# A change to a kernel

A Trainium2 kernel in raw Bass for eight cores. Each change is traced through the code before it is run; then its result is given, and at the end why.

## The inputs

From the reference program:

~~~python
kernel_name = 'mk_seq_postln_d1_jaxref_1024_e2a92d'
~~~

The reference program's inputs, by name, type and shape, before any split over the cores:

~~~text
L0_attn_x: float32 [1, 16384, 1024]
L0_attn_time_mix_k: float32 [1, 1, 1024]
L0_attn_time_mix_v: float32 [1, 1, 1024]
L0_attn_time_mix_r: float32 [1, 1, 1024]
L0_attn_time_decay: float32 [16, 64]
L0_attn_time_first: float32 [16, 64]
L0_attn_Wk: float32 [1024, 1024]
L0_attn_Wv: float32 [1024, 1024]
L0_attn_Wr: float32 [1024, 1024]
L0_attn_Wo: float32 [1024, 1024]
L0_attn_ln_g: float32 [1024]
L0_attn_ln_b: float32 [1024]
L0_ffn_gate_w: float32 [8, 1024]
L0_ffn_w_up: float32 [8, 2048, 1024]
L0_ffn_w_down: float32 [8, 1024, 2048]
L0_ffn_expert_bias: float32 [8]
~~~

## The kernel

This version passes the check below. Parts that the changes do not touch are left out, as marked.

~~~python
import contextlib
import numpy as np
import concourse.bass as bass
import concourse.mybir as mybir
from concourse.bass_utils import run_bass_kernel_spmd
F32 = mybir.dt.float32
BF16 = mybir.dt.bfloat16
I32 = mybir.dt.int32
U8 = mybir.dt.uint8
AF = mybir.ActivationFunctionType
ALU = mybir.AluOpType
AX = mybir.AxisListType
NCORES = 8
C = 1024
KC = 8
TC = 2048
WARM = 512
TT = 512
NT = 1 + TC // TT
NE = 8
HID = 2048
HC = HID // 128
LN_EPS = 1e-5
NEG = -1e30
NSUB = TC // 128
# ... lines 26 to 31 stand in the diff
ORDER = [0] + [u for i in range(1, SPLIT) for u in (i, SPLIT + i - 1)]
NLIST = len(ORDER)
assert sorted(ORDER) == list(range(NPAIR))
FIRST = [2 * _n for _n in range(NLIST + 1)]
SET = [int(u >= SPLIT) for u in ORDER]
TURN = [u - SPLIT * int(u >= SPLIT) for u in ORDER]
CST = {}
# ... lines 39 to 45 stand in the diff
CSTW = _n
class Signal:
    def __init__(self, sem, known):
        self.sem = sem
# ... lines 50 to 52 left out
    def up(self, *event, step=1):
        self.n += step
        self.found[event] = self.n
        return self.sem, step
    def at(self, *event):
# ... lines 58 to 73 stand in the diff
    xr_d = nc.dram_tensor("xr", [TC, C], F32, kind="ExternalInput").ap()
    wk_d = nc.dram_tensor("wk", [128, KC * C], F32, kind="ExternalInput").ap()
    wv_d = nc.dram_tensor("wv", [128, KC * C], F32, kind="ExternalInput").ap()
    wr_d = nc.dram_tensor("wr", [128, KC * C], F32, kind="ExternalInput").ap()
    wo_d = nc.dram_tensor("wo", [128, KC * C], F32, kind="ExternalInput").ap()
    wx_d = nc.dram_tensor("wx", [NE * 16 * 128, QE // 4], F32, kind="ExternalInput").ap()
# ... lines 80 to 86 stand in the diff
    with st:
        def sb(name, shape, dt):
            return st.enter_context(nc.sbuf_tensor(name, shape, dt))
        W8 = sb("W8", [128, NSLOT * QE * 2], U8)
        XTN = KC * (TT + 1)
        F8 = sb("F8", [128, 4 * XTN + 6 * 8192 + 4096], U8)
        CONST = sb("CONST", [128, CSTW], F32)
# ... lines 94 to 96 left out
        SMALL = sb("SMALL", [128, 96], F32)
        MASK1 = sb("MASK1", [128, NSUB * NE], BF16)
        MASK2 = sb("MASK2", [128, NSUB * NE], BF16)
        PRE = sb("PRE", [128, 32], BF16)
        CUM = sb("CUM", [128, NE], BF16)
# ... lines 102 to 109 stand in the diff
        WW2 = sb("WW2", [128, NSUB], F32)
        RT = sb("RT", [128, 320], F32)
        EX = sb("EX", [128, 112], F32)
# ... lines 113 to 120 stand in the diff
            return CONST[:, lo + a:(hi if b is None else lo + b)]
        TRI = CONSTB[:, 0:128]
        ONEB = CONSTB[:, 128:256]
        IDB = CONSTB[:, 256:384]
        IDF = c("ident")
        SL = 2 * QE
        SLOT = [W8[:, i * SL:(i + 1) * SL].bitcast(BF16) for i in range(NSLOT)]
        WKT, WVT, WRT, WOT = [w.rearrange("p (k m) -> p k m", k=KC) for w in SLOT[0:4]]
        O = W8[:, 4 * SL:4 * SL + 8192].bitcast(BF16).rearrange("p (k t) -> p k t", k=KC)
        OSQ = W8[:, 4 * SL + 8192:5 * SL].bitcast(BF16).rearrange("p (k t) -> p k t", k=KC)
        ACCG = W8[:, 4 * SL:4 * SL + 4096].bitcast(F32)
        ACCB = W8[:, 4 * SL + 4096:4 * SL + 8192].bitcast(F32)
        MEANW = W8[:, 4 * SL + 8192:4 * SL + 12288].bitcast(F32)
        ONES = W8[:, 4 * SL + 12288:4 * SL + 12800].bitcast(F32)
# ... lines 135 to 140 stand in the diff
        XT = F8[:, 0:4 * XTN].bitcast(F32).rearrange("p (k t) -> p k t", k=KC)
        MK, MV, MR = [[F8[:, 4 * XTN + (2 * i + b) * 8192:4 * XTN + (2 * i + b + 1) * 8192].bitcast(BF16)
# ... lines 143 to 156 stand in the diff
        PB = [p.bitcast(BF16) for p in P]
        sg = {s: Signal(st.enter_context(nc.semaphore(s)), known and known[s]) for s in SIGNALS}
# ... lines 159 to 165 stand in the diff
            return sg[name].up(*event)
        V, S, T_, G, SY = nc.vector, nc.scalar, nc.tensor, nc.gpsimd, nc.sync
        blk = st.enter_context(nc.Block())
        LAST = NT - 1
        @blk.tensor
        def _(eng):
            def wait(name, *event):
                eng.wait_ge(sg[name].sem, sg[name].at(*event))
            def project(bank, w, x, mc):
                for kc in range(KC):
                    ins = T_.matmul(P[bank], w[:, kc, mc * 128:(mc + 1) * 128], x[:, kc, :],
                                    start=(kc == 0), stop=(kc == KC - 1))
                return ins
            def gate_round(t, m, bank):
                j, half = divmod(m, 2)
                wait("a_x1", t, j)
                for i in range(4):
                    k = half * 4 + i
                    ins = T_.transpose(P[bank][:, i * 128:(i + 1) * 128],
                                       ZX[:, j, k * 128:(k + 1) * 128], IDF)
                ins.then_inc(*up("p_round", t, m))
            def logits(t, j):
                wait("a_gt", t, 2 * j + 1)
                if t > 1 and j == 0:
                    wait("a_score", t - 1)
                    wait("v_dst", t - 1, "d")
                for k in range(KC):
                    ins = T_.matmul(P[7][:, j * 8:(j + 1) * 8], GT[:, k, :],
                                    c("gate", k * 8, k * 8 + 8),
                                    start=(k == 0), stop=(k == KC - 1))
                ins.then_inc(*up("p_logit", t, j))
            def rank(t):
                wait("v_pre", t)
                wait("a_score", t)
# ... lines 200 to 211 stand in the diff
                        wait("a_k", t - 1, KC - 2 + mc)
                    if t > 1 and mc == 0:
                        wait("v_st", t - 1, "mean")
                    project(mc % 2, WKT, MK[b], mc).then_inc(*up("p_k", t, mc))
                    if mc == 0:
                        eng.wait_ge(sem["d_wv"], 16)
# ... lines 218 to 222 left out
                    if t > 1 and mc == 0:
                        wait("v_z", t - 1, 2)
# ... lines 225 to 227 left out
                            eng.wait_ge(sem["d_wr"], 16)
# ... lines 229 to 242 left out
            def stats(t):
# ... lines 244 to 246 left out
                    eng.wait_ge(sem["d_cstb"], 16)
                for j in range(4):
                    for i, src in enumerate((O, OSQ)):
                        for kc in range(KC):
                            ins = T_.matmul(P[0][:, 2 * j + i:2 * j + i + 1],
# ... lines 252 to 254 left out
            def out_proj(t):
                if t == 1:
                    wait("v_wo", KC - 1)
                for j in range(4):
                    if j >= 2:
                        wait("v_z", t, j - 2)
                    for n in range(2):
                        for kc in range(KC):
                            ins = T_.matmul(P[2 + 2 * (j % 2) + n], O[:, kc, j * 128:(j + 1) * 128],
                                            WOT[:, kc, n * 512:(n + 1) * 512],
                                            start=(kc == 0), stop=(kc == KC - 1))
                    ins.then_inc(*up("p_wo", t, j))
            attention(0)
            wait("v_acc", "b", KC - 1)
            wait("v_set", 0)
            for n in range(2):
                T_.matmul(P[4 + n], ONES, ACCG[:, n * 512:(n + 1) * 512], start=True, stop=True)
                ins = T_.matmul(P[6 + n], ONES, ACCB[:, n * 512:(n + 1) * 512],
                                start=True, stop=True)
            ins.then_inc(*up("p_setup"))
            wait("v_wo", KC - 1)
            wait("a_cvec")
            for t in range(1, NT):
                attention(t)
# ... lines 279 to 311 stand in the diff
                q = 4 * SET[n] + quarter
                eng.wait_ge(wsem[q], 64 * (TURN[n] + 1))
                return SLOT[q]
            def up_group(n):
                cols = 256
                wait("a_xt", FIRST[n + 1] - 1)
# ... lines 318 to 329 stand in the diff
                w = weights(n, 2 + half).rearrange("p (k m) -> p k m", k=HC)
                for b in range(2):
                    blk = FIRST[n] + b
# ... lines 333 to 339 stand in the diff
            for blk in range(2):
                rows_t(blk)
            for n in range(NLIST):
                up_group(n)
                for half in range(2):
                    if n + 1 < NLIST:
                        rows_t(FIRST[n + 1] + half)
                    if half == 0:
                        wait("v_h", n, HC - 1)
                    down_half(n, half)
        @blk.vector
        def _(eng):
            def wait(name, *event):
                eng.wait_ge(sg[name].sem, sg[name].at(*event))
# ... lines 354 to 400 left out
                eng.wait_ge(sem["d_wo"], 16)
# ... lines 402 to 429 left out
                V.tensor_tensor(MSQ, MEAN, MEAN, ALU.mult).then_inc(*up("v_st", t, "sq"))
                wait("v_st", t, "sq")
                V.tensor_tensor(VAR, VAR, MSQ, ALU.subtract).then_inc(*up("v_st", t, "var"))
# ... lines 433 to 445 left out
                V.tensor_scalar(mean, s_, 1.0 / C, None, ALU.mult).then_inc(*up("v_ln", t, j, "m"))
                wait("a_sq", t, j)
                wait("v_ln", t, j, "m")
                V.tensor_tensor(sq, mean, mean, ALU.mult).then_inc(*up("v_ln", t, j, "sq"))
# ... lines 450 to 452 left out
                V.tensor_tensor(var, var, sq, ALU.subtract).then_inc(*up("v_ln", t, j, "v"))
# ... lines 454 to 462 left out
            BI, EQ, PR, B2, DD, TM, TN = [RT[:, 32 * i:32 * i + 32] for i in range(1, 8)]
# ... lines 464 to 469 left out
                V.tensor_reduce(M1, by_e(src), AX.X, ALU.max).then_inc(*up("v_mask", t, n, "max"))
# ... lines 471 to 476 left out
                V.tensor_reduce(F1, by_e(PR), AX.X, ALU.max).then_inc(*up("v_mask", t, n, "first"))
# ... lines 478 to 481 left out
            def masks(t):
                q = (t - 1) * 32
                wait("a_score", t)
                V.tensor_tensor(BI, SC, c("eb"), ALU.add).then_inc(*up("v_mask", t, "b"))
                wait("v_mask", t, "b")
                top(t, BI, MASK1[:, q:q + 32], 1)
                V.scalar_tensor_tensor(B2, MASK1[:, q:q + 32], NEG, BI, ALU.mult, ALU.add
                                       ).then_inc(*up("v_mask", t, "b2"))
                wait("v_mask", t, "b2")
                top(t, B2, MASK2[:, q:q + 32], 2)
                if t > 1:
                    wait("p_rank", t - 1)
                V.tensor_tensor(BOTH[:, :], MASK1[:, q:q + 32], MASK2[:, q:q + 32], ALU.add
                                ).then_inc(*up("v_mask", t, "both"))
                V.tensor_copy(PRE[:, 0:8], CUM[:, :]).then_inc(*up("v_mask", t, "p0"))
                wait("v_mask", t, "p0")
                for j in range(1, 5):
                    dst = PRE[:, 8 * j:8 * j + 8] if j < 4 else CUM[:, :]
                    ins = V.tensor_tensor(dst, PRE[:, 8 * j - 8:8 * j], BOTH[:, 8 * j - 8:8 * j],
                                          ALU.add)
                    if j < 4:
                        ins.then_inc(*up("v_mask", t, "p", j))
                        wait("v_mask", t, "p", j)
                    else:
                        ins.then_inc(*up("v_pre", t))
                for i, (m, ww) in enumerate(((MASK1, WW1), (MASK2, WW2))):
                    V.tensor_tensor(TM, m[:, q:q + 32], SC, ALU.mult).then_inc(*up("v_mask", t, "w", i))
                    wait("v_mask", t, "w", i)
                    V.tensor_reduce(ww[:, 4 * t - 4:4 * t], by_e(TM), AX.X, ALU.add
                                    ).then_inc(*up("v_mask", t, "ww", i))
                    wait("v_mask", t, "ww", i)
            def places(t):
                q = (t - 1) * 32
                wait("p_rank", t)
# ... lines 516 to 531 stand in the diff
                mixes(0, kc, "kv")
            wait("a_dec")
            for mc in range(KC):
                chain(0, mc)
            setup()
            for t in range(1, NT):
                for mc in range(KC):
                    chain(t, mc)
# ... lines 540 to 545 stand in the diff
                zed(t, 2)
                norm1b(t, 0)
                norm1(t, 1)
                zed(t, 3)
                norm1b(t, 1)
                norm1(t, 2)
# ... lines 552 to 565 stand in the diff
            K8 = view(RT, 0, [8, 8], [1, 8])
            V.tensor_tensor(K8, view(EX, ROWS, [1, 8], [0, 8]),
                            view(CONST, CST["k256"][0], [0, 8], [1, 8]), ALU.is_gt
                            ).then_inc(*up("v_tab", "over"))
            wait("v_tab", "over")
            V.tensor_reduce(ex(PAIRS), K8, AX.X, ALU.add).then_inc(*up("v_tab", "pairs"))
            wait("v_tab", "pairs")
            V.tensor_tensor(K8, view(EX, PAIRS, [0, 8], [1, 8]),
                            view(CONST, CST["lt"][0], [8, 8], [1, 8]), ALU.mult
                            ).then_inc(*up("v_tab", "lt"))
            wait("v_tab", "lt")
            V.tensor_reduce(ex(BEFORE), K8, AX.X, ALU.add).then_inc(*up("v_tab", "before"))
            wait("v_tab", "before")
            V.tensor_tensor(view(RT, 64, [8, 2], [1, 8]), view(EX, PAIRS, [8, 2], [1, 8]),
                            view(CONST, CST["eq"][0], [0, 2], [1, 8]), ALU.mult
                            ).then_inc(*up("v_tab", "mine"))
            wait("v_tab", "mine")
            V.tensor_reduce(ex(SEL, 2), view(RT, 64, [8, 2], [1, 8]), AX.X, ALU.add
                            ).then_inc(*up("v_tab", "sel"))
            AT, LEFT, PLACE = [ex(SEL + 2 + i, 1) for i in range(3)]
            wait("v_tab", "sel")
            V.scalar_tensor_tensor(LEFT, ex(SEL, 1), -2.0, c("j"), ALU.mult, ALU.add
                                   ).then_inc(*up("v_tab", "left"))
            V.scalar_tensor_tensor(AT, ex(SEL + 1, 1), 2.0, c("j1"), ALU.mult, ALU.add
                                   ).then_inc(*up("v_tab", "at"))
            wait("v_tab", "at")
            V.scalar_tensor_tensor(PLACE, LEFT, 0.0, AT, ALU.is_lt, ALU.mult).then_inc(*up("v_tab", "place"))
# ... lines 593 to 619 stand in the diff
            def tables():
                V.scalar_tensor_tensor(ex(BASE), ex(BEFORE), 256.0, c("e2k"), ALU.mult, ALU.subtract
                                       ).then_inc(*up("v_fin", "base"))
                wait("v_fin", "base")
            def positions(a, m, d, pi):
                V.tensor_tensor(P8, view(m, 0, [8, NSUB], [1, 8]), view(EX, BASE, [0, NSUB], [1, 8]), ALU.mult
                                ).then_inc(*up("v_fin", a, "x"))
                wait("v_fin", a, "x")
                V.tensor_reduce(RT[:, 128:128 + NSUB], P8, AX.X, ALU.add).then_inc(*up("v_fin", a, "base"))
                wait("v_fin", a, "base")
                V.tensor_tensor(pi[:, :], RT[:, 128:128 + NSUB], d[:, :], ALU.add
                                ).then_inc(*up("v_fin", a, "pos"))
                wait("v_fin", a, "pos")
            def squares(n):
# ... lines 634 to 649 stand in the diff
                    rows_out(n, b)
                if n == 4:
                    tables()
                if n == 5:
                    positions("a", MASK1, D1, PI1)
                if n == 10:
                    positions("b", MASK2, D2, PI2)
                if n == 15:
                    for i, ww in enumerate((WW1, WW2)):
# ... lines 659 to 670 stand in the diff
                V.scalar_tensor_tensor(OUT[:, i, :], YA[:, 2 * i + 1, :], WW2[:, i:i + 1], OUT[:, i, :],
                                       ALU.mult, ALU.add, accum_out=col(0, i)
                                       ).then_inc(*up("v_z2", i))
# ... lines 674 to 702 left out
        def _(eng):
            def wait(name, *event):
                eng.wait_ge(sg[name].sem, sg[name].at(*event))
# ... lines 706 to 719 left out
            def gate_copy(t, m, bank):
                half = m % 2
                wait("p_round", t, m)
                if m >= 2:
                    wait("p_logit", t, m // 2 - 1)
                elif t > 1:
                    wait("p_logit", t - 1, 3)
                S.activation(GT[:, 4 * half:4 * half + 4, :].rearrange("p k t -> p (k t)"), P[bank],
                             AF.Copy).then_inc(*up("a_gt", t, m))
# ... lines 729 to 738 left out
                    eng.wait_ge(sem["d_x1"], 16 * 4 * (t - 1))
# ... lines 740 to 750 left out
            eng.wait_ge(sem["d_cst"], 16)
# ... lines 752 to 756 left out
            for t in range(1, NT):
# ... lines 758 to 768 left out
                wait("v_st", t, "var")
                S.activation(STD, VAR, AF.Sqrt).then_inc(*up("a_root", t, "o"))
# ... lines 771 to 773 left out
                square(t, 2)
                normal(t, 1)
                square(t, 3)
# ... lines 777 to 792 stand in the diff
                wait("p_xt", blk)
# ... lines 794 to 800 stand in the diff
            for n in range(NLIST):
                for hb in range(HC):
                    relu(n, hb)
# ... lines 804 to 820 left out
        def _(eng):
            def wait(name, *event):
                eng.wait_ge(sg[name].sem, sg[name].at(*event))
            def delta(t, kc):
                if kc == 0:
                    eng.wait_ge(sem["d_x"], 16 * (t + 1))
# ... lines 827 to 832 left out
                G.tensor_tensor(D[kc % 2], XT[:, kc, 1:TT + 1], XT[:, kc, 0:TT], ALU.subtract
                                ).then_inc(*up("g_d", t, kc))
            def residual(t, j):
                eng.wait_ge(xrsem[j], 16 * t)
# ... lines 837 to 852 stand in the diff
                    m = ORDER.index(ORDER[n] - 1)
                    wait(*(("p_up", m, 7), ("p_up", m, 15), ("p_dn", m, 1, 0), ("p_dn", m, 1, 1))[quarter])
                for k in range(4):
                    col = 16 * ORDER[n] + 4 * quarter + k
                    G.indirect_dma_start(SLOT[q][:, k * 2048:(k + 1) * 2048], None, wx_d,
                                         bass.IndirectOffsetOnAxis(WIDX[:, col:col + 1], 0),
                                         bounds_check=LAST_ROW, oob_is_err=False
                                         ).then_inc(wsem[q], 16)
            def gather(n):
                for b in range(2):
                    blk = FIRST[n] + b
                    if blk >= RING:
                        wait("p_xt", blk - RING)
                    col = 2 * ORDER[n] + b
                    G.indirect_dma_start(XG[:, blk % RING, :], None, x1_d,
# ... lines 868 to 874 stand in the diff
            for kc in range(KC):
                delta(0, kc)
            G.dma_start(WRT, wr_d.rearrange("p (k m) -> p k m", k=KC)).then_inc(sem["d_wr"], 16)
            for kc in range(KC):
                delta(1, kc)
            for t in range(1, NT):
# ... lines 881 to 918 stand in the diff
                                         bass.IndirectOffsetOnAxis(pi[:, i:i + 1], 0)
                                         ).then_inc(tsem[i], 16)
            for i in range(NSUB):
                eng.wait_ge(tsem[i], 32)
        @blk.sync
        def _(eng):
            def wait(name, *event):
                eng.wait_ge(sg[name].sem, sg[name].at(*event))
            def x_load(t):
                SY.dma_start(XT, xt_d[t].rearrange("p (k t) -> p k t", k=KC)).then_inc(sem["d_x"], 16)
# ... lines 929 to 937 stand in the diff
            wait("v_mixk", 1, KC - 1)
            wait("v_mixv", 1, KC - 1)
            wait("v_mixr", 1, KC - 1)
            x_load(2)
            for t in range(1, NT):
                for j in range(4):
                    if t == 1:
                        wait("v_wo", KC - 1)
                    else:
                        wait("p_round", t - 1, 2 * j + 1)
                    r = (t - 1) * TT + j * 128
                    SY.dma_start(ZX[:, j, :], xr_d[r:r + 128, :]).then_inc(xrsem[j], 16)
                if t + 2 < NT:
                    wait("v_mixr", t + 1, KC - 1)
                    x_load(t + 2)
                for j in range(4):
                    wait("a_x1b", t, j)
# ... lines 955 to 976 stand in the diff
    nc, again = build_once(counts)
    assert counts == again
    return nc
# ... lines 980 to 984 left out
def kernel(L0_attn_x, L0_attn_time_mix_k, L0_attn_time_mix_v, L0_attn_time_mix_r,
# ... lines 986 to 989 left out
    def put(name, value):
        lo, hi = CST[name]
        cst[:, lo:hi] = value
# ... lines 993 to 1001 left out
    put("b", vec(L0_attn_ln_b))
    gate = np.asarray(L0_ffn_gate_w, np.float32)
    put("gate", gate.T.reshape(KC, 128, NE).transpose(1, 0, 2).reshape(128, KC * NE))
    put("ident", np.eye(128, dtype=np.float32))
# ... lines 1006 to 1012 stand in the diff
    put("j", np.tile(np.arange(16), NE)[:, None])
    put("j1", 1 + np.tile(np.arange(16), NE)[:, None])
    put("iota1", 1 + np.arange(NBLK)[None, :])
    put("erow", np.repeat(16 * 128 * (1 + np.arange(NE)), 16)[:, None])
# ... lines 1017 to 1025 left out
    up = np.asarray(L0_ffn_w_up, np.float32).transpose(0, 2, 1)
# ... lines 1027 to 1037 left out
    for core in range(NCORES):
        lo = core * TC - (WARM + 1)
        hi = (core + 1) * TC
# ... lines 1041 to 1052 left out
~~~

## The check

Each version is built for the chip and then run in the instruction-level simulator with its race detector on. The run must end, and the outputs must be finite and agree with the reference within bounds. A version can fail by a data race, a semaphore race, a deadlock, NaN or inf, wrong values, a read of memory that it has not written, or a refusal by the build. The simulator fills memory that was never written with NaN and refuses most reads of bytes that still belong to an earlier tile. The race detector takes semaphore waits and drains, with what follows from them, as order. Queue order serves between TensorE's matmuls and transposes, except in the row-tile case below; on another engine it does not order a compute instruction's write after an earlier compute instruction's read, whatever the distance. It also counts as data races, when nothing orders them, two engines on one PSUM bank and 32-partition quadrant, reads included; two matmuls from different row tiles of one tiling mode into one bank and quadrant; and two Pool instructions in which different Q7 cores both read or both write the same 16 partitions, the cores being counted from each operand's start partition. A wait on an engine's compute instruction covers its earlier compute instructions. Most reads of SBUF or PSUM bytes last written under another tensor's name are refused, padding included.

## Change 1, to the kernel above

~~~diff
--- before.py
+++ after.py
@@ -26,6 +26,8 @@
 QE = 8192
 NSLOT = 8
 RING = 8
+NRE = 8
+NYB = 8
 NPAIR = 23
 SPLIT = 12
 NBLK = 2 * NPAIR
@@ -39,7 +41,7 @@
 _n = 0
 for _name, _w in (("tmk", 8), ("tmv", 8), ("tmr", 8), ("td", 8), ("tf", 8), ("g", 8), ("b", 8),
                   ("gate", 64), ("ident", 128), ("eb", 32), ("pri", 32), ("ebase", 32),
-                  ("token", 16), ("k256", 8), ("lt", 64), ("eq", 8), ("j", 1), ("j1", 1),
+                  ("p", 1), ("sub", 16), ("iota", 128), ("k256", 8), ("lt", 64), ("eq", 8), ("j", 1), ("j1", 1),
                   ("iota1", NBLK), ("erow", 128), ("wrow", 16), ("e2k", 8)):
     CST[_name] = (_n, _n + _w)
     _n += _w
@@ -58,16 +60,16 @@
         return self.known[event] if self.known is not None else 1
 def view(t, first, *dims, partitions=128):
     return bass.AP(t, first, [[t.shape[1], partitions], *[list(d) for d in dims]])
-SIGNALS = ("p_k", "p_v", "p_r", "p_stat", "p_wo", "p_round", "p_logit", "p_rank", "p_setup", "p_count",
+SIGNALS = ("p_k", "p_v", "p_r", "p_stat", "p_wo", "p_round", "p_logit", "p_rank", "p_setup", "p_count", "p_tok",
            "p_up", "p_dn", "p_xt",
            "a_dec", "a_k", "a_osq", "a_cvec", "a_sq", "a_root", "a_x1b", "a_x1", "a_gt", "a_score",
            "a_relu", "a_xt", "a_ss", "a_sd", "a_out",
            "v_tm", "v_mixk", "v_mixv", "v_mixr", "v_kv", "v_scan", "v_state", "v_wkv", "v_o", "v_acc",
-           "v_wo", "v_st", "v_z", "v_ln", "v_mask", "v_pre", "v_dst", "v_tab", "v_fin", "v_h", "v_yb",
+           "v_wo", "v_st", "v_z", "v_ln", "v_mask", "v_pre", "v_dst", "v_hot", "v_tok", "v_tab", "v_fin", "v_h", "v_yb",
            "v_z1", "v_z2", "v_nm", "v_set",
-           "g_d", "g_x", "g_one")
-LOADS = ("d_cst", "d_cstb", "d_pad", "d_tok", "d_wk", "d_wv", "d_wr", "d_wo", "d_x", "d_x1", "d_sc",
-         "d_xr0", "d_xr1", "d_xr2", "d_xr3", "d_x1in", "d_out", "d_y0", "d_y1", "d_y2")
+           "g_d", "g_x")
+LOADS = ("d_cst", "d_cstb", "d_pre", "d_wk", "d_wv", "d_wr", "d_wo", "d_x", "d_x1",
+         "d_xr0", "d_xr1", "d_xr2", "d_xr3", "d_x1in", "d_out", "d_y")
 def build_once(known):
     nc = bass.Bass("TRN2", target_bir_lowering=False)
     xt_d = nc.dram_tensor("xt", [NT, 128, KC * (TT + 1)], F32, kind="ExternalInput").ap()
@@ -80,7 +82,6 @@
     cst_d = nc.dram_tensor("cst", [128, CSTW], F32, kind="ExternalInput").ap()
     cstb_d = nc.dram_tensor("cstb", [128, 384], F32, kind="ExternalInput").ap()
     out_d = nc.dram_tensor("out", [TC, C], F32, kind="ExternalOutput").ap()
-    tok_d = nc.dram_tensor("tok", [NE * TC, 1], F32, kind="Internal").ap()
     x1_d = nc.dram_tensor("x1", [TC, C], BF16, kind="Internal").ap()
     y_d = nc.dram_tensor("y", [NBLK * 128, C], BF16, kind="Internal").ap()
     st = contextlib.ExitStack()
@@ -102,8 +103,10 @@
         BOTH = sb("BOTH", [128, 32], BF16)
         D1 = sb("D1", [128, NSUB], F32)
         D2 = sb("D2", [128, NSUB], F32)
-        DI1 = sb("DI1", [128, NSUB], I32)
-        DI2 = sb("DI2", [128, NSUB], I32)
+        LOI = sb("LOI", [128, 16], I32)
+        HILO = sb("HILO", [128, 16], F32)
+        TOKS = sb("TOKS", [128, 256], F32)
+        HIGH = sb("HIGH", [128, 8 * 128], BF16)
         PI1 = sb("PI1", [128, NSUB], I32)
         PI2 = sb("PI2", [128, NSUB], I32)
         WW1 = sb("WW1", [128, NSUB], F32)
@@ -113,8 +116,7 @@
         TOK = sb("TOK", [128, 128], F32)
         ONEHOT = sb("ONEHOT", [128, NBLK], F32)
         IDX = sb("IDX", [128, NBLK], I32)
-        WIDX = sb("WIDX", [128, 16 * NPAIR], I32)
-        GROUP = sb("GROUP", [128, 2 * NPAIR], F32)
+        GROUP = sb("GROUP", [128, 2 * NPAIR + 1], F32)
         LASTS = sb("LASTS", [128, 6 * NSUB], F32)
         def c(name, a=0, b=None):
             lo, hi = CST[name]
@@ -135,6 +137,7 @@
         ZX = W8[:, 5 * SL:6 * SL].bitcast(F32).rearrange("p (j c) -> p j c", j=4)
         X1B = W8[:, 6 * SL:6 * SL + 8192].bitcast(BF16).rearrange("p (n c) -> p n c", n=4)
         GT = W8[:, 6 * SL + 8192:6 * SL + 12288].bitcast(F32).rearrange("p (k t) -> p k t", k=KC)
+        LOW = W8[:, 6 * SL + 12288:7 * SL].bitcast(BF16).rearrange("p (n r) -> p n r", n=8)
         WOS = W8[:, 5 * SL:7 * SL].bitcast(F32).rearrange("p (k m) -> p k m", k=KC)
         KB, KV, A, D = [[W8[:, 7 * SL + 4096 * n + 2048 * i:7 * SL + 4096 * n + 2048 * (i + 1)].bitcast(F32)
                          for i in range(2)] for n in range(4)]
@@ -143,14 +146,16 @@
                        .rearrange("p (k t) -> p k t", k=KC) for b in range(2)] for i in range(3)]
         CV = F8[:, 4 * XTN + 49152:4 * XTN + 53248].bitcast(F32)
         XG = F8[:, 0:16384].bitcast(BF16).rearrange("p (n c) -> p n c", n=RING)
-        XTT = [F8[:, 16384 + 8192 * i:24576 + 8192 * i].bitcast(BF16).rearrange("p (k t) -> p k t", k=KC)
+        XTT = [F8[:, 16384 + 4096 * i:20480 + 4096 * i].bitcast(BF16).rearrange("p (k t) -> p k t", k=KC)
                for i in range(2)]
-        HT = F8[:, 32768:49152].bitcast(BF16).rearrange("p (k t) -> p k t", k=HC)
-        RE = [F8[:, 57344 + 1024 * i:58368 + 1024 * i].bitcast(BF16) for i in range(2)]
-        YB = [F8[:, 59392 + 2048 * i:61440 + 2048 * i].bitcast(BF16) for i in range(3)]
-        JUNK = HT.rearrange("p k t -> p (k t)")
+        HT = [F8[:, 24576 + 8192 * i:32768 + 8192 * i].bitcast(BF16).rearrange("p (k t) -> p k t", k=HC)
+              for i in range(2)]
+        RE = [F8[:, 40960 + 512 * i:41472 + 512 * i].bitcast(BF16) for i in range(NRE)]
+        YB = [F8[:, 45056 + 2048 * i:47104 + 2048 * i].bitcast(BF16) for i in range(NYB)]
+        WIDX = F8[:, 61440:61440 + 64 * NPAIR].bitcast(I32)
+        JUNK = F8[:, 40960:45056].bitcast(BF16)
         YA = W8[:, 4 * SL:8 * SL].bitcast(BF16).rearrange("p (n c) -> p n c", n=2 * NSUB)
-        X1L = F8[:, 0:32768].bitcast(BF16).rearrange("p (n c) -> p n c", n=NSUB)
+        X1L = [F8[:, o:o + 2048].bitcast(BF16) for o in [2048 * i for i in range(12)] + [32768 + 2048 * i for i in range(4)]]
         OUT = W8[:, 0:4 * SL].bitcast(F32).rearrange("p (n c) -> p n c", n=NSUB)
         U = [st.enter_context(nc.psum_tensor(f"U{i}", [128, 1024], F32)) for i in range(4)]
         P = [U[i // 2][:, (i % 2) * 512:(i % 2) * 512 + 512] for i in range(8)]
@@ -159,7 +164,7 @@
         sem = {s: st.enter_context(nc.semaphore(s)) for s in LOADS}
         wsem = [st.enter_context(nc.semaphore(f"w{i}")) for i in range(NSLOT)]
         gsem = [st.enter_context(nc.semaphore(f"rows{s}")) for s in range(RING)]
-        ysem = [sem["d_y0"], sem["d_y1"], sem["d_y2"]]
+        ysem = [st.enter_context(nc.semaphore(f"y{i}")) for i in range(NYB)]
         tsem = [st.enter_context(nc.semaphore(f"ya{i}")) for i in range(NSUB)]
         xrsem = [sem["d_xr0"], sem["d_xr1"], sem["d_xr2"], sem["d_xr3"]]
         def up(name, *event):
@@ -200,12 +205,20 @@
                 T_.matmul(P[7][:, 64:96], TRI, BOTH[:, :], start=True, stop=False)
                 T_.matmul(P[7][:, 64:96], ONEB, PRE[:, :], start=False, stop=True
                           ).then_inc(*up("p_rank", t))
+            def tokens(t):
+                wait("v_hot", t, "s")
+                for i in range(8):
+                    ins = T_.matmul(P[1][:, 0:256], HIGH[:, i * 128:(i + 1) * 128], LOW[:, i, :],
+                                    start=(i == 0), stop=(i == 7))
+                ins.then_inc(*up("p_tok", t))
             def attention(t):
                 b = t % 2
                 for mc in range(KC):
                     if mc == 0:
                         eng.wait_ge(sem["d_wk"], 16)
                         wait("v_mixk", t, KC - 1)
+                    if t > 3 and mc == 1:
+                        wait("v_tok", t - 3)
                     if mc >= 2:
                         wait("a_k", t, mc - 2)
                     elif t > 0:
@@ -279,33 +292,40 @@
                 if t > 1:
                     logits(t - 1, 3)
                 stats(t)
+                if t > 2:
+                    tokens(t - 2)
                 out_proj(t)
             rank(LAST - 1)
             for m in range(8):
-                bank = (0, 1, 6)[m % 3]
+                bank = (0, 2, 6)[m % 3]
                 if m >= 3:
                     wait("a_gt", LAST, m - 3)
+                elif bank == 2:
+                    wait("v_z", LAST, 2)
                 elif bank == 0:
                     wait("v_st", LAST, "mean")
                 gate_round(LAST, m, bank)
                 if m in (3, 5, 7):
                     logits(LAST, m // 2 - 1)
             logits(LAST, 3)
+            tokens(LAST - 1)
             rank(LAST)
             T_.matmul(P[6][:, 0:8], ONEB, CUM[:, :], start=True, stop=True
                       ).then_inc(*up("p_count", 0))
+            wait("v_tok", LAST - 1)
+            tokens(LAST)
             wait("v_tab", "hot")
             T_.matmul(P[6][:, 16:16 + NBLK], c("erow"), ONEHOT[:, :], start=True, stop=True
                       ).then_inc(*up("p_count", 1))
-            eng.wait_ge(sem["d_tok"], 16)
+            wait("v_tab", "tok")
             T_.matmul(P[0][:, 64:64 + NBLK], TOK[:, :], ONEHOT[:, :], start=True, stop=True
                       ).then_inc(*up("p_count", 2))
             def rows_t(blk):
                 eng.wait_ge(gsem[blk % RING], 16 * (blk // RING + 1))
-                if blk >= 2:
-                    wait("a_xt", blk - 2)
+                if blk >= 1:
+                    wait("a_xt", blk - 1)
                 for k in range(KC):
-                    ins = T_.transpose(PB[2 + blk % 2][:, k * 128:(k + 1) * 128],
+                    ins = T_.transpose(PB[3][:, k * 128:(k + 1) * 128],
                                        XG[:, blk % RING, k * 128:(k + 1) * 128], IDB)
                 ins.then_inc(*up("p_xt", blk))
             def weights(n, quarter):
@@ -318,12 +338,12 @@
                 for hb in range(HC):
                     if hb % 8 == 0:
                         w = weights(n, hb // 8).rearrange("p (k m) -> p k m", k=KC)
-                    if hb >= 2:
-                        wait("a_relu", n, hb - 2)
+                    if hb >= 3:
+                        wait("a_relu", n, hb - 3)
                     elif n > 0:
-                        wait("a_relu", n - 1, HC - 2 + hb)
+                        wait("a_relu", n - 1, HC - 3 + hb)
                     for k in range(KC):
-                        ins = T_.matmul(P[hb % 2][:, 0:cols], w[:, k, (hb % 8) * 128:(hb % 8 + 1) * 128],
+                        ins = T_.matmul(P[(HC * n + hb) % 3][:, 0:cols], w[:, k, (hb % 8) * 128:(hb % 8 + 1) * 128],
                                         XTT[n % 2][:, k, 0:cols], start=(k == 0), stop=(k == KC - 1))
                     ins.then_inc(*up("p_up", n, hb))
             def down_half(n, half):
@@ -333,7 +353,7 @@
                     if half == 0 and blk >= 2:
                         wait("v_yb", blk - 2)
                     for k in range(HC):
-                        ins = T_.matmul(P[4 + 2 * (blk % 2) + half], HT[:, k, b * 128:(b + 1) * 128],
+                        ins = T_.matmul(P[4 + 2 * (blk % 2) + half], HT[n % 2][:, k, b * 128:(b + 1) * 128],
                                         w[:, k, :], start=(k == 0), stop=(k == HC - 1))
                     ins.then_inc(*up("p_dn", n, b, half))
             wait("v_tab", "idx")
@@ -516,16 +536,52 @@
                 V.tensor_tensor(DD, U[3][:, 512 + 64:512 + 96], c("ebase"), ALU.add
                                 ).then_inc(*up("v_dst", t, "d"))
                 wait("v_dst", t, "d")
-                for i, (m, d, di, tmp) in enumerate(((MASK1, D1, DI1, TM), (MASK2, D2, DI2, TN))):
+                for i, (m, d, tmp) in enumerate(((MASK1, D1, TM), (MASK2, D2, TN))):
                     V.tensor_tensor(tmp, m[:, q:q + 32], DD, ALU.mult).then_inc(*up("v_dst", t, "m", i))
                     wait("v_dst", t, "m", i)
                     V.tensor_reduce(d[:, 4 * t - 4:4 * t], by_e(tmp), AX.X, ALU.add
                                     ).then_inc(*up("v_dst", t, "s", i))
+                for i, d in enumerate((D1, D2)):
                     wait("v_dst", t, "s", i)
-                    V.tensor_copy(di[:, 4 * t - 4:4 * t], d[:, 4 * t - 4:4 * t]
+                    V.tensor_copy(LOI[:, 4 * i:4 * i + 4], d[:, 4 * t - 4:4 * t]
                                   ).then_inc(*up("v_dst", t, "i", i))
+                wait("v_dst", t, "i", 1)
+                V.tensor_scalar(LOI[:, 8:16], LOI[:, 0:8], 127, None, ALU.bitwise_and
+                                ).then_inc(*up("v_dst", t, "and"))
+                wait("v_dst", t, "and")
+                V.tensor_copy(HILO[:, 0:8], LOI[:, 8:16]).then_inc(*up("v_dst", t, "lo"))
+                wait("v_dst", t, "lo")
+                for i, d in enumerate((D1, D2)):
+                    V.tensor_tensor(HILO[:, 8 + 4 * i:12 + 4 * i], d[:, 4 * t - 4:4 * t],
+                                    HILO[:, 4 * i:4 * i + 4], ALU.subtract).then_inc(*up("v_dst", t, "hi", i))
+                iota = view(CONST, CST["iota"][0], [0, 8], [1, 128])
+                if t > 1:
+                    wait("p_tok", t - 1)
+                V.tensor_tensor(LOW[:, :, 128:256], iota, view(HILO, 0, [1, 8], [0, 128]), ALU.is_equal
+                                ).then_inc(*up("v_hot", t, "lo"))
+                wait("v_dst", t, "hi", 1)
+                V.scalar_tensor_tensor(view(HIGH, 0, [128, 8], [1, 128]), iota, 128.0,
+                                       view(HILO, 8, [1, 8], [0, 128]), ALU.mult, ALU.is_equal
+                                       ).then_inc(*up("v_hot", t, "hi"))
+                wait("v_hot", t, "lo")
+                V.tensor_scalar(LOW[:, :, 0:128], LOW[:, :, 128:256], c("p"), None, ALU.mult
+                                ).then_inc(*up("v_hot", t, "p"))
+                wait("v_hot", t, "p")
+                for i in range(2):
+                    V.tensor_tensor(LOW[:, 4 * i:4 * i + 4, 128:256], LOW[:, 4 * i:4 * i + 4, 128:256],
+                                    view(CONST, CST["sub"][0] + 4 * t - 4, [1, 4], [0, 128]), ALU.mult
+                                    ).then_inc(*up("v_hot", t, "s") if i else up("v_hot", t, "s0"))
+            def add_tokens(t):
+                wait("p_tok", t)
+                if t == 1:
+                    V.tensor_copy(TOKS[:, :], P[1][:, 0:256]).then_inc(*up("v_tok", t))
+                else:
+                    wait("v_tok", t - 1)
+                    V.tensor_tensor(TOKS[:, :], TOKS[:, :], P[1][:, 0:256], ALU.add
+                                    ).then_inc(*up("v_tok", t))
             V.memset(ONES, 1.0).then_inc(*up("v_set", 0))
             V.memset(CUM[:, :], 0.0).then_inc(*up("v_set", 1))
+            V.memset(GROUP[:, 0:1], 2048.0).then_inc(*up("v_set", 2))
             wait("v_set", 1)
             eng.wait_ge(sem["d_cst"], 16)
             for kc in range(KC):
@@ -540,6 +596,10 @@
                     if mc == 1 and t > 2:
                         places(t - 2)
                 norm0(t)
+                if t > 1:
+                    masks(t - 1)
+                if t > 2:
+                    add_tokens(t - 2)
                 zed(t, 0)
                 zed(t, 1)
                 norm1(t, 0)
@@ -552,14 +612,14 @@
                 norm1b(t, 2)
                 norm1(t, 3)
                 norm1b(t, 3)
-                if t > 1:
-                    masks(t - 1)
             places(LAST - 1)
             masks(LAST)
+            add_tokens(LAST - 1)
             wait("v_pre", LAST)
             ROWS, PAIRS, BEFORE, BASE, SEL = 0, 8, 16, 24, 32
             def ex(first, n=8):
                 return EX[:, first:first + n]
+            places(LAST)
             wait("p_count", 0)
             V.tensor_copy(ex(ROWS), P[6][:, 0:8]).then_inc(*up("v_tab", "n"))
             wait("v_tab", "n")
@@ -593,27 +653,27 @@
             wait("v_tab", "place")
             V.tensor_scalar(ONEHOT[:, :], c("iota1"), PLACE, None, ALU.is_equal
                             ).then_inc(*up("v_tab", "hot"))
-            places(LAST)
             wait("p_count", 1)
-            FROM, SKIP = GROUP[:, 0:NPAIR], GROUP[:, NPAIR:2 * NPAIR]
+            FROM, SKIP = GROUP[:, 1:NPAIR + 1], GROUP[:, NPAIR + 1:2 * NPAIR + 1]
             V.tensor_copy(FROM, view(U[3], 16, [2, NPAIR])).then_inc(*up("v_tab", "from"))
             wait("v_tab", "from")
             V.tensor_scalar(SKIP, FROM, 0.0, None, ALU.is_equal).then_inc(*up("v_tab", "empty"))
-            V.tensor_tensor(RT[:, 1:NPAIR], GROUP[:, 1:NPAIR], GROUP[:, 0:NPAIR - 1], ALU.is_equal
+            V.tensor_tensor(RT[:, 0:NPAIR], FROM, GROUP[:, 0:NPAIR], ALU.is_equal
                             ).then_inc(*up("v_tab", "again"))
             wait("v_tab", "again")
-            V.tensor_tensor(SKIP[:, 1:NPAIR], SKIP[:, 1:NPAIR], RT[:, 1:NPAIR], ALU.add
-                            ).then_inc(*up("v_tab", "skip"))
-            BOTH_FIRST = view(GROUP, 0, [SPLIT, 2])
-            V.tensor_scalar(BOTH_FIRST, BOTH_FIRST, 2048.0, None, ALU.max).then_inc(*up("v_tab", "first"))
+            V.tensor_tensor(SKIP, SKIP, RT[:, 0:NPAIR], ALU.add).then_inc(*up("v_tab", "skip"))
             wait("v_tab", "skip")
-            V.memset(view(GROUP, NPAIR, [SPLIT, 2]), 0.0).then_inc(*up("v_tab", "always"))
+            V.memset(SKIP[:, SPLIT:SPLIT + 1], 0.0).then_inc(*up("v_tab", "always"))
             wait("v_tab", "always")
             V.scalar_tensor_tensor(FROM, SKIP, 65536.0, FROM, ALU.mult, ALU.add).then_inc(*up("v_tab", "row"))
             wait("v_tab", "row")
-            V.tensor_tensor(view(WIDX, 0, [16, NPAIR], [1, 16]), view(GROUP, 0, [1, NPAIR], [0, 16]),
+            V.tensor_tensor(WIDX.rearrange("p (n k) -> p n k", k=16), view(GROUP, 1, [1, NPAIR], [0, 16]),
                             view(CONST, CST["wrow"][0], [0, NPAIR], [1, 16]), ALU.add
                             ).then_inc(*up("v_tab", "widx"))
+            add_tokens(LAST)
+            wait("v_tok", LAST)
+            V.scalar_tensor_tensor(TOK[:, :], TOKS[:, 128:256], 128.0, TOKS[:, 0:128], ALU.mult, ALU.add
+                                   ).then_inc(*up("v_tab", "tok"))
             wait("p_count", 2)
             V.tensor_copy(IDX[:, :], P[0][:, 64:64 + NBLK]).then_inc(*up("v_tab", "idx"))
             P8 = view(RT, 0, [8, NSUB], [1, 8])
@@ -634,16 +694,16 @@
                 cols = 256
                 for hb in range(HC):
                     wait("a_relu", n, hb)
-                    if n > 0 and hb == 0:
-                        wait("p_dn", n - 1, 1, 1)
-                    V.tensor_tensor(HT[:, hb, 0:cols], RE[hb % 2][:, 0:cols], RE[hb % 2][:, 0:cols], ALU.mult
+                    if n > 1 and hb == 0:
+                        wait("p_dn", n - 2, 1, 1)
+                    V.tensor_tensor(HT[n % 2][:, hb, 0:cols], RE[hb % NRE], RE[hb % NRE], ALU.mult
                                     ).then_inc(*up("v_h", n, hb))
             def rows_out(n, b):
                 blk = FIRST[n] + b
                 wait("p_dn", n, b, 1)
-                if blk >= 3:
-                    eng.wait_ge(ysem[blk % 3], 16 * (blk // 3))
-                V.tensor_copy(YB[blk % 3], U[2 + blk % 2][:, :]).then_inc(*up("v_yb", blk))
+                if blk >= NYB:
+                    eng.wait_ge(ysem[blk % NYB], 16 * (blk // NYB))
+                V.tensor_copy(YB[blk % NYB], U[2 + blk % 2][:, :]).then_inc(*up("v_yb", blk))
             for n in range(NLIST):
                 squares(n)
                 for b in range(2):
@@ -659,12 +719,12 @@
                         V.tensor_tensor(ww[:, :], ww[:, :], ww[:, :], ALU.mult
                                         ).then_inc(*up("v_fin", "w2", i))
             wait("v_fin", "w2", 1)
-            eng.wait_ge(sem["d_x1in"], 16)
+            eng.wait_ge(sem["d_x1in"], 32)
             def col(k, i):
                 return LASTS[:, k * NSUB + i:k * NSUB + i + 1]
             def sum_a(i):
                 eng.wait_ge(tsem[i], 32)
-                V.scalar_tensor_tensor(OUT[:, i, :], YA[:, 2 * i, :], WW1[:, i:i + 1], X1L[:, i, :],
+                V.scalar_tensor_tensor(OUT[:, i, :], YA[:, 2 * i, :], WW1[:, i:i + 1], X1L[i],
                                        ALU.mult, ALU.add).then_inc(*up("v_z1", i))
             def sum_b(i):
                 wait("v_z1", i)
@@ -777,16 +837,18 @@
                 normal(t, 2)
                 normal(t, 3)
             for m in range(8):
-                gate_copy(LAST, m, (0, 1, 6)[m % 3])
+                gate_copy(LAST, m, (0, 2, 6)[m % 3])
+                if m == 4:
+                    S.activation(SMALL[:, 80:81], SMALL[:, 32:33], AF.Sigmoid)
             score(LAST)
             def relu(n, hb):
                 cols = 256
                 wait("p_up", n, hb)
-                if hb >= 2:
-                    wait("v_h", n, hb - 2)
+                if hb >= NRE:
+                    wait("v_h", n, hb - NRE)
                 elif n > 0:
-                    wait("v_h", n - 1, HC - 2 + hb)
-                S.activation(RE[hb % 2][:, 0:cols], P[hb % 2][:, 0:cols], AF.Relu
+                    wait("v_h", n - 1, HC - NRE + hb)
+                S.activation(RE[hb % NRE], P[(HC * n + hb) % 3][:, 0:cols], AF.Relu
                              ).then_inc(*up("a_relu", n, hb))
             def rows_t(n, b):
                 blk = FIRST[n] + b
@@ -794,7 +856,7 @@
                 if n >= 2 and b == 0:
                     wait("p_up", n - 2, HC - 1)
                 S.activation(XTT[n % 2][:, :, b * 128:(b + 1) * 128],
-                             PB[2 + blk % 2].rearrange("p (k t) -> p k t", k=KC), AF.Copy
+                             PB[3].rearrange("p (k t) -> p k t", k=KC), AF.Copy
                              ).then_inc(*up("a_xt", blk))
             for b in range(2):
                 rows_t(0, b)
@@ -837,16 +899,10 @@
                 if t == 1 and j == 0:
                     wait("a_cvec")
                 G.tensor_tensor(ZX[:, j, :], ZX[:, j, :], CV, ALU.add).then_inc(*up("g_x", t, j))
-            def scatter(t):
-                if t == 1:
-                    eng.wait_ge(sem["d_pad"], 16)
-                for j in range(4):
-                    n = 4 * t - 4 + j
-                    for i, di in enumerate((DI1, DI2)):
-                        wait("v_dst", t, "i", i)
-                        G.indirect_dma_start(tok_d, bass.IndirectOffsetOnAxis(di[:, n:n + 1], 0),
-                                             c("token", n, n + 1), None
-                                             ).then_inc(sem["d_sc"], 16)
+            def preload(quarter):
+                G.dma_start(SLOT[quarter].rearrange("p (k c) -> p k c", k=4),
+                            wx_d[512 * quarter:512 * quarter + 512, :].rearrange("(k p) c -> p k c", p=128)
+                            ).then_inc(sem["d_pre"], 16)
             def load(n, quarter):
                 q = 4 * SET[n] + quarter
                 if TURN[n] > 0:
@@ -868,7 +924,6 @@
                                          bass.IndirectOffsetOnAxis(IDX[:, col:col + 1], 0)
                                          ).then_inc(gsem[blk % RING], 16)
             LAST_ROW = G.to_reg(NE * 16 * 128 - 1)
-            G.memset(TOK[:, :], 0.0).then_inc(*up("g_one"))
             G.dma_start(CONSTB[:, :], cstb_d).then_inc(sem["d_cstb"], 16)
             G.dma_start(WKT, wk_d.rearrange("p (k m) -> p k m", k=KC)).then_inc(sem["d_wk"], 16)
             G.dma_start(WVT, wv_d.rearrange("p (k m) -> p k m", k=KC)).then_inc(sem["d_wv"], 16)
@@ -881,38 +936,46 @@
                 for kc in range(KC):
                     if t + 1 < NT:
                         delta(t + 1, kc)
-                if t > 2:
-                    scatter(t - 2)
                 for j in range(4):
                     residual(t, j)
-            scatter(LAST - 1)
-            scatter(LAST)
+            wait("p_r", LAST, KC - 1)
+            for quarter in range(3):
+                preload(quarter)
+            wait("p_wo", LAST, 3)
+            preload(3)
+            eng.wait_ge(sem["d_pre"], 64)
             wait("v_tab", "widx")
-            wait("p_wo", LAST, 3)
             load(0, 0)
             wait("v_tab", "idx")
             eng.wait_ge(sem["d_x1"], 16 * 16)
             gather(0)
             load(0, 1)
+            gather(1)
             load(0, 2)
             load(0, 3)
-            gather(1)
-            for quarter in range(4):
-                load(2, quarter)
+            load(2, 0)
+            load(1, 0)
+            load(1, 1)
+            load(2, 1)
+            load(1, 2)
+            load(1, 3)
+            load(2, 2)
+            load(2, 3)
             gather(2)
-            for quarter in range(4):
-                load(1, quarter)
             for n in range(3, NLIST):
                 gather(n)
                 for quarter in range(4):
                     load(n, quarter)
             wait("p_xt", NBLK - 1)
             wait("p_up", NLIST - 1, HC - 1)
-            G.dma_start(X1L, x1_d.rearrange("(n p) c -> p n c", p=128)).then_inc(sem["d_x1in"], 16)
+            G.dma_start(F8[:, 0:24576].bitcast(BF16).rearrange("p (n c) -> p n c", n=12),
+                        x1_d[0:1536, :].rearrange("(n p) c -> p n c", p=128)).then_inc(sem["d_x1in"], 16)
+            G.dma_start(F8[:, 32768:40960].bitcast(BF16).rearrange("p (n c) -> p n c", n=4),
+                        x1_d[1536:2048, :].rearrange("(n p) c -> p n c", p=128)).then_inc(sem["d_x1in"], 16)
             wait("p_dn", NLIST - 1, 1, 1)
             wait("v_fin", "b", "pos")
-            for i in range(3):
-                eng.wait_ge(ysem[i], 16 * len(range(i, NBLK, 3)))
+            for i in range(NYB):
+                eng.wait_ge(ysem[i], 16 * len(range(i, NBLK, NYB)))
             for i in range(NSUB):
                 for k, pi in enumerate((PI1, PI2)):
                     G.indirect_dma_start(YA[:, 2 * i + k, :], None, y_d,
@@ -929,9 +992,6 @@
             SY.dma_start(CONST[:, :], cst_d).then_inc(sem["d_cst"], 16)
             x_load(0)
             SY.dma_start(WOS, wo_d.rearrange("p (k m) -> p k m", k=KC)).then_inc(sem["d_wo"], 16)
-            wait("g_one")
-            SY.dma_start(tok_d.rearrange("(p n) o -> p (n o)", p=128), TOK[:, :]
-                         ).then_inc(sem["d_pad"], 16)
             wait("v_mixk", 0, KC - 1)
             wait("v_mixv", 0, KC - 1)
             x_load(1)
@@ -955,22 +1015,18 @@
                     r = (t - 1) * TT + j * 128
                     SY.dma_start(x1_d[r:r + 128, :], X1B[:, j, :]
                                  ).then_inc(sem["d_x1"], 16)
-            eng.wait_ge(sem["d_pad"], 16)
-            eng.wait_ge(sem["d_sc"], 16 * 32)
-            SY.dma_start(TOK[:, :], tok_d.rearrange("(p n) o -> p (n o)", p=128)
-                         ).then_inc(sem["d_tok"], 16)
             for n in range(NLIST):
                 for b in range(2):
                     blk, place = FIRST[n] + b, 2 * ORDER[n] + b
                     wait("v_yb", blk)
-                    SY.dma_start(y_d[place * 128:(place + 1) * 128, :], YB[blk % 3]
-                                 ).then_inc(ysem[blk % 3], 16)
+                    SY.dma_start(y_d[place * 128:(place + 1) * 128, :], YB[blk % NYB]
+                                 ).then_inc(ysem[blk % NYB], 16)
             for i in range(NSUB):
                 wait("a_out", i)
                 SY.dma_start(out_d[i * 128:(i + 1) * 128, :], OUT[:, i, :]).then_inc(sem["d_out"], 16)
             eng.wait_ge(sem["d_out"], 16 * NSUB)
-            for i in range(3):
-                eng.wait_ge(ysem[i], 16 * len(range(i, NBLK, 3)))
+            for i in range(NYB):
+                eng.wait_ge(ysem[i], 16 * len(range(i, NBLK, NYB)))
     return nc, {s: sg[s].found for s in SIGNALS}
 def build_nc():
     _, counts = build_once(None)
@@ -1006,7 +1062,9 @@
     put("eb", np.tile(np.asarray(L0_ffn_expert_bias, np.float32).reshape(1, NE), (1, 4)))
     put("pri", np.tile(NE - np.arange(NE), 4)[None, :])
     put("ebase", np.tile(TC * np.arange(NE), 4)[None, :])
-    put("token", 128 * np.arange(NSUB)[None, :] + np.arange(128)[:, None])
+    put("p", np.arange(128)[:, None])
+    put("sub", np.arange(NSUB)[None, :])
+    put("iota", np.arange(128)[None, :])
     put("k256", 256 * np.arange(8)[None, :])
     put("lt", np.tril(np.ones((NE, NE)), -1).reshape(1, -1))
     put("eq", np.repeat(np.eye(NE), 16, axis=0))
~~~

### Trace

1. Hunks in order.
- Constants: NRE=8, NYB=8; CST drops "token", adds "p", "sub", "iota".
- Signals: adds p_tok, v_hot, v_tok, d_pre, d_y; removes g_one, d_pad, d_tok, d_sc, d_y0 to d_y2. Eight `y{i}` semaphores appear.
- The DRAM `tok` goes. LOI, HILO, TOKS, HIGH appear; WIDX moves into F8; GROUP is 47 wide; LOW takes the tail of W8 slot 6.
- F8 is re-laid: XTT, two HT, eight RE, eight YB, WIDX, JUNK, X1L.
- TensorE: tokens() into P[1]; LAST gate rounds use bank 2 for 1; up-projection rotates banks 0 to 2; row transposes use bank 3 only.
- VectorE: one-hots, add_tokens, masks moved, places(LAST) moved, new skip rule.
- ScalarE: dummy Sigmoid, new rings. Pool: preload instead of scatter, load order, split X1L load. Sync: tok transfers gone, YB ring of 8.

2. F8 bytes: XG 0–16384, XTT 16384–24576, HT 24576–40960, RE 40960–45056, YB 45056–61440, WIDX 61440–62912. They are disjoint, and F8 has 4·4104+49152+4096 = 69664 bytes. XTT holds 8×256 bf16, HT 16×256, RE 256. WIDX lies over MR[1], read last by the t=3 projections, long before "widx". No overlap is live.

3. LOW is 16384−12288 = 4096 bytes = 8×256 bf16. It lies over the tail of WOS. TensorE waits for `v_wo` KC−1 before attention(1), and places(1) waits for `p_rank`, so the staging reads precede it. Slot 6 is refilled by load(1,2), after "idx", which follows p_count 2, which follows tokens(LAST).

4. SBUF: W8 131072, F8 69664, CONST 769·4 = 3076, HIGH 2048, TOKS 1024, RT 1280, the other visible tensors about 3.5 KiB, CONSTB 768 if bf16. That is about 212,384 bytes against about 212,992. Lines 94–96 hide the remaining tensors, so the total cannot be formed; moving WIDX out saves 1472 bytes. This stays a residual risk. Semaphores: 58+16+8+8+8+16 = 114 of the 256 on the core, of which some are reserved.

5. Is the token table right? D is a position up to 16383. `bitwise_and` 127 gives the low part; subtraction gives the high part as a multiple of 128, compared with 128·iota. tokens sums HIGH.T @ LOW over 8 pieces, with LOW carrying p in the first 128 columns and sub in the rest. TOK = 128·sub + p at [position//128, position%128], the layout that the old rearrangement gave. Values up to 127 are exact in bf16, and unfilled positions give 0, the old pad.

6. Same-engine hazards in places: LOI, HILO and LOW each have a wait before reuse; HIGH's writer "hi" waits for `v_dst hi 1`. HILO[8:16] is rewritten next t after `wait("v_hot", t, "p")`, which covers "hi". LOW and HIGH against TensorE: `wait("p_tok", t - 1)`. `*up(...) if i else up(...)` parses as the star of the whole conditional, so both arms give a pair.

7. Bank 1: LAST = 4. tokens(1) runs after stats(3); add_tokens(1) reads at vector t=3; attention(4) mc 1 waits for v_tok(1). tokens(2) after stats(4) follows logits(3,3), whose wait on a_gt(3,7) covers ScalarE's earlier k copies out of bank 1; the wait that opens stats is left out. Does tokens(3) lack a wait for add_tokens(2)? It waits for v_hot(3,"s"), which VectorE issues after the loop, hence after add_tokens(2). tokens(4) has `wait("v_tok", LAST - 1)`.

8. Bank 2 in the LAST gate: m=1 waits for v_z(4,2), the last U[1] reader; m=4 and m=7 wait for a_gt(4,1) and a_gt(4,4). Banks 6 and 0 are reused for counts after logits(4,3), which waits for a_gt(4,7).

9. Does moving masks(t−1) ahead of zed deadlock? It needs a_score(t−1). The printed ScalarE loop has Sqrt STD, then three hidden lines before square(t,2) that fit two squares and one normal, so score sits before the root. logits(t−1,3) precedes stats(t), and add_tokens(t−2) needs tokens(t−2), issued before out_proj. No cycle.
At the tail: tokens(3), rank(4), count 0, tokens(4) on TensorE against add_tokens(3), places(4), count 0, "hot", count 1, add_tokens(4), "tok", count 2 on VectorE. Each wait points backward.

10. Skip rule. GROUP[0]=2048 marks expert 0, so pair 0 with expert 0 is skipped and keeps the preload of rows 0–2047. `FROM` at SPLIT lost its max with 2048: can pair 12 be empty, leaving its `FROM` 0? 2048 tokens times two choices make 4096 rows, at least 16 pairs of 256; pairs 0 to 15 are always filled, so pair 12 is real. Empty pairs keep older weights, as intended. The GROUP memset is covered by later VectorE self-waits before "again".

11. Preload: slots 0–2 after p_r(4,7), slot 3 after p_wo(4,3), then `eng.wait_ge(sem["d_pre"], 64)` before any load. The f32 to bf16 cast is issued from Pool, where the Trainium skill's DMA page puts casting DMAs. `[128,4,2048]` matches both sides.

12. Load order: n=1 is pair 1, set 0, turn 1; n=2 is pair 12, set 1. load(1,q) waits for p_up(0,7), p_up(0,15), p_dn(0,1,0), p_dn(0,1,1). TensorE needs gather(1) during n=0, and it is now issued before them. gather(2) comes after p_dn(0,1,1) and is needed only in n=1. load(3) needs n=1, gather(4) is needed in n=3. No cycle.

13. FFN rings: (16n+hb)%3 is freed by a_relu three back, indices 13+hb across n. RE waits eight back, v_h(n−1, 8+hb). HT[n%2] waits for p_dn(n−2,1,1). Bank 3 waits for a_xt(blk−1); TensorE's second rows_t follows the first copy, which ScalarE makes after relu(n,15). Banks 0 to 3 start after "idx". YB slot blk%8 waits for 16·(blk//8), so one transfer is in flight per semaphore.

14. X1L: 0–24576 is XG and XTT, freed by p_xt(45) and p_up(22,15); 32768–40960 is HT[1], read last by n=21, ahead of p_up(22,15). d_x1in is waited to 32. JUNK over RE is written after the last squares. Its hidden use and SMALL columns 32 and 80 cannot be checked.

15. Nothing printed fails. The riskiest new access is tokens(LAST−1) overwriting P[1], closed by `wait("v_hot", t, "s")`. Remaining doubt lies in SBUF space and the hidden SMALL and JUNK users. The forecast is a pass.

Verdict before the run: it passes the check (chance of passing: 77 in 100).

### Result

The version passed the check.

## Why change 1 passed

A near version failed with a data race:

~~~text
RaceCondition: Single-core race (core 0)
WRITE(F8) without proper synchronization with prior op WRITE(F8) which is DVE instruction #1043, but this WRITE is only synchronized with DVE instructions through #1042. The current op is SDMA packets on SWDGE queue 0 (qPoolDynamic) engines 0,1,2,3,4,5,6,7,8,9,10,11,12,13,14,15 (#422 on engine 0).
Prior Instruction I-9658 : DVE TensorTensor out=[dt.bfloat16@F8_set+13568:[[34832, 128], [1, 256]]] in=[dt.bfloat16@F8_set+21760:[[34832, 128], [1, 256]], dt.bfloat16@F8_set+21760:[[34832, 128], [1, 256]]] op=AluOpType.mult  update:S[v_h]++1
[cut]
~~~

From that version to this one:

~~~diff
--- before.py
+++ after.py
@@ -156,5 +156,5 @@
         JUNK = F8[:, 40960:45056].bitcast(BF16)
         YA = W8[:, 4 * SL:8 * SL].bitcast(BF16).rearrange("p (n c) -> p n c", n=2 * NSUB)
-        X1L = F8[:, 0:32768].bitcast(BF16).rearrange("p (n c) -> p n c", n=NSUB)
+        X1L = [F8[:, o:o + 2048].bitcast(BF16) for o in [2048 * i for i in range(12)] + [32768 + 2048 * i for i in range(4)]]
         OUT = W8[:, 0:4 * SL].bitcast(F32).rearrange("p (n c) -> p n c", n=NSUB)
         U = [st.enter_context(nc.psum_tensor(f"U{i}", [128, 1024], F32)) for i in range(4)]
@@ -720,10 +720,10 @@
                                         ).then_inc(*up("v_fin", "w2", i))
             wait("v_fin", "w2", 1)
-            eng.wait_ge(sem["d_x1in"], 16)
+            eng.wait_ge(sem["d_x1in"], 32)
             def col(k, i):
                 return LASTS[:, k * NSUB + i:k * NSUB + i + 1]
             def sum_a(i):
                 eng.wait_ge(tsem[i], 32)
-                V.scalar_tensor_tensor(OUT[:, i, :], YA[:, 2 * i, :], WW1[:, i:i + 1], X1L[:, i, :],
+                V.scalar_tensor_tensor(OUT[:, i, :], YA[:, 2 * i, :], WW1[:, i:i + 1], X1L[i],
                                        ALU.mult, ALU.add).then_inc(*up("v_z1", i))
             def sum_b(i):
@@ -969,5 +969,8 @@
             wait("p_xt", NBLK - 1)
             wait("p_up", NLIST - 1, HC - 1)
-            G.dma_start(X1L, x1_d.rearrange("(n p) c -> p n c", p=128)).then_inc(sem["d_x1in"], 16)
+            G.dma_start(F8[:, 0:24576].bitcast(BF16).rearrange("p (n c) -> p n c", n=12),
+                        x1_d[0:1536, :].rearrange("(n p) c -> p n c", p=128)).then_inc(sem["d_x1in"], 16)
+            G.dma_start(F8[:, 32768:40960].bitcast(BF16).rearrange("p (n c) -> p n c", n=4),
+                        x1_d[1536:2048, :].rearrange("(n p) c -> p n c", p=128)).then_inc(sem["d_x1in"], 16)
             wait("p_dn", NLIST - 1, 1, 1)
             wait("v_fin", "b", "pos")
~~~

The easiest place to break is the final `X1L` load, issued after `wait("p_up", NLIST - 1, HC - 1)`, before the last squares and down-projection finish. With 23 list entries the last is n=22, which uses HT[0], bytes 24576–32768.

The near version's `X1L = F8[:, 0:32768]` covered HT[0]. Its message names a DVE multiply writing bf16 element 13568, byte 27136. That is 2560 past 24576, hence hb=5; its input, element 21760, is byte 43520, RE[5].

p_up(22,15) waits for a_relu(22,12), which waits for v_h(22,4), because `wait("v_h", n, hb - NRE)` looks eight back. So hb=4 is the last square ordered before the load, and hb=5 the first that is not, matching "only synchronized with DVE instructions through #1042".

The passing version skips HT[0]: it fills 0–24576 and 32768–40960. The latter is HT[1], read last by n=21, whose matmuls precede up_group(22) on TensorE. XG is freed by p_xt(45), XTT by p_up(22,15). Two DMAs add 16 each, so the wait becomes 32.

The deciding rule, from the check, is that a wait on an engine's compute instruction covers its earlier compute instructions, with what follows from their own waits, and not the later ones.

On a chip. No chip run of this version is shown, and a pass in the simulator leaves that open.

The trace in hindsight. The forecast was right. Step 14 decides it: it gives both byte ranges and why p_up(22,15) frees HT[1]. It did not say that HT[0] stays live then, which is why the gap exists.

Step 3 is false at "Slot 6 is refilled by load(1,2)": n=1 has set 0, so slot 6 is filled first by load(2,2), as step 12's own sets imply. load(2,2) also follows the "idx" wait, so LOW stays safe.

Step 4's 212,384 bytes recounts exactly for the printed tensors (211,616) plus its assumed 768 for `CONSTB`, whose declaration is left out. Step 9's ScalarE order and step 7's stats wait rest on left-out lines. The pass settles, for the check, the SBUF doubt and the hidden SMALL and JUNK users.

To carry over. When a late load reuses the bytes of a double-buffered scratch, work out which buffer the last trip uses. Check that the load skips that buffer, or that its wait covers that trip's last writes and reads, not just the stage that feeds them.
